# A change to a kernel

A Trainium2 kernel in raw Bass. Each change is traced through the code before it is run; then its result is given, and at the end why.

## The inputs

From the reference program:

~~~python
kernel_name = 'mk_flamingo_gated_d2_seqx_r8_78e6f4'
~~~

The reference program's inputs, by name, type and shape:

~~~text
x: float32 [8, 256, 128]
ctx_1024: float32 [8, 1601, 128]
fside_Bx16xSxS2_0: float32 [8, 16, 256, 1601]
fside_SxS2_0: float32 [256, 1601]
_lenS2: int32 [8]
mask_BxS2_bf0: bool [8, 1601]
g_xattn: float32 [2]
g_ffn: float32 [2]
L0_xattn_Wq: float32 [128, 128]
L0_xattn_bq: float32 [128]
L0_xattn_Wk: float32 [128, 128]
L0_xattn_bk: float32 [128]
L0_xattn_Wv: float32 [128, 128]
L0_xattn_bv: float32 [128]
L0_xattn_Wo: float32 [128, 128]
L0_xattn_bo: float32 [128]
L0_ffn_Wg: float32 [128, 8]
L0_ffn_W1: float32 [8, 128, 256]
L0_ffn_W2: float32 [8, 256, 128]
L1_xattn_ln_g: float32 [128]
L1_xattn_ln_b: float32 [128]
L1_xattn_Wq: float32 [128, 1024]
L1_xattn_bq: float32 [1024]
L1_xattn_Wk: float32 [128, 1024]
L1_xattn_bk: float32 [1024]
L1_xattn_Wv: float32 [128, 1024]
L1_xattn_bv: float32 [1024]
L1_xattn_Wo: float32 [1024, 128]
L1_xattn_bo: float32 [128]
L1_ffn_gate_weight: float32 [32, 128]
L1_ffn_e_score_correction_bias: float32 [32]
L1_ffn_experts_gate_up: float32 [32, 128, 128]
L1_ffn_experts_down: float32 [32, 128, 64]
L1_ffn_shared_gate_w: float32 [128, 128]
L1_ffn_shared_up_w: float32 [128, 128]
L1_ffn_shared_down_w: float32 [128, 128]
~~~

## The kernel

This version passes the check below. Parts that the changes do not touch are left out, as marked.

~~~python
from contextlib import ExitStack
import numpy as np
import concourse.bass as bass
import concourse.mybir as mybir
from concourse.alu_op_type import AluOpType as ALU
ACT = mybir.ActivationFunctionType
AX = mybir.AxisListType
F32 = mybir.dt.float32
F16 = mybir.dt.float16
I32 = mybir.dt.int32
U8 = mybir.dt.uint8
P = 128
B, T, E = 8, 256, 128
S = 1601
H = 16
TT = T // P
NT = B * TT
TOK = B * T
SC = -(-S // P)
FULL = S // P
REST = S - FULL * P
BANK = 512
SPANS = [(o, min(BANK, S - o)) for o in range(0, S, BANK)]
GROUPS = [range(4 * g, min(4 * g + 4, SC)) for g in range(4)]
# ... lines 25 to 35 left out
UB = H * TT
# ... lines 37 to 52 left out
        ins = nc.vector.bn_stats(m.stats[:, k, :], src[:, k, :])
# ... lines 54 to 56 left out
        ins = nc.vector.bn_aggr(m.mv[:, k, :], m.stats[:, k, :])
# ... lines 58 to 64 left out
        ins = nc.vector.tensor_scalar(dst[:, k, :], src[:, k, :], m.mv[:, k, 0:1], m.rstd[:, k:k + 1],
                                      ALU.subtract, ALU.mult)
# ... lines 67 to 71 left out
def block_load(nc, m, s, dram):
    with nc.Block() as block:
# ... lines 74 to 87 left out
        def _(dve):
            dve.wait_ge(s.load, 16 * (1 + len(LOADED)))
            ln_vector(nc, dve, m, s, m.x, m.xn, 0)
            nc.vector.memset(m.xn[:, NT:NT + TT, :], 0.0)
# ... lines 92 to 97 left out
VW = D0 + 1
HEADS = B * H
# ... lines 100 to 105 left out
QUARTERS = 4 * (-(-SC // 2))
MASK_ROUNDS = 4
FAR = 60000.0
SLOT_BANKS = [([0, 4], [1, 5]), ([2, 6], [3, 7]), ([8, 12], [9]), ([10], [11])]
SLOT_ORDER = [[c for bank in banks for c in bank] for banks in SLOT_BANKS]
SLOT_START = [sum(len(x) for x in SLOT_ORDER[:i]) for i in range(4)]
PROB_ORDER = [c for slot in SLOT_ORDER for c in slot]
def key_cols(c, q):
    o = c % 4 // 2 * BANK + c // 4 * P + 32 * q
    return slice(o, o + 32)
def chunks_of(q):
    return [c for c in range(SC) if c % 4 == q]
def block_attention0(nc, m, s, dram):
    with ExitStack() as stack:
        def sb(name, shape, dt=F32):
            return stack.enter_context(nc.sbuf_tensor(name, shape, dt))
        w = Named()
        w.values = sb("a0_values", [P, B, SC, H, VW])
# ... lines 124 to 126 left out
        w.heads = sb("a0_heads", [P, NT, H, VW])
# ... lines 128 to 131 left out
        w.banks = [m.psT[0], m.psT[1], m.psT[2], m.psO]
# ... lines 133 to 135 left out
def tokens(v, tiles_first):
    return v.rearrange("e (b t p) -> e b p t", b=2, t=TT) if tiles_first else v.rearrange("e (b p t) -> e b p t", b=2, t=TT)
# ... lines 138 to 149 left out
def prepare0(nc, m, s, dram, w):
# ... lines 151 to 159 left out
    mask_step, cleared, q_done, padded = (s.sem(f"p0_{n}") for n in ("mask_step", "cleared", "q_done", "padded"))
    per_round = QUARTERS // MASK_ROUNDS
    rounds = [range(r, r + per_round) for r in range(0, QUARTERS, per_round)]
    with ExitStack() as stack:
        def sb(name, shape, dt=F32):
            return stack.enter_context(nc.sbuf_tensor(name, shape, dt))
        ctx, ctxT = sb("p0_ctx", [P, 2, SC, E]), sb("p0_ctxT", [P, 2, KW])
# ... lines 167 to 171 left out
        with nc.Block() as block:
            @block.sync
            def _(sp):
# ... lines 175 to 181 left out
                def load_mask(r):
                    if r > 0:
                        sp.wait_ge(mask_step, 3 * r)
                    for half in range(2):
                        for part in range(2):
                            p0 = 64 * half + 32 * part
                            sp.dma_start(raw[p0:p0 + 32, :, :], dram["mask_t"][32 * half:32 * half + 32,
# ... lines 189 to 203 left out
                for nb in range(B):
                    for q in range(4):
                        sp.wait_ge(kv_free[q], 2 * nb + 2)
                    for r, part in enumerate((0, 1, 0)):
                        sp.dma_start(w.kd[nb, D0 * r:D0 * (r + 1), :, :].rearrange("d h c -> (d h) c"),
                                     kst[:, nb % 2, part, :]).then_inc(keys_stored[nb % 2], 16)
                    if nb + 2 < B:
                        load(nb + 2)
                    if nb == 0:
# ... lines 213 to 217 left out
                        for r, part in enumerate((0, 0, 1)):
                            sp.dma_start(w.qd[D0 * r:D0 * (r + 1), :, :].rearrange("d h t -> (d h) t"),
                                         qst[:, part, :]).then_inc(rows_stored, 16)
# ... lines 221 to 232 left out
            def _(pe):
# ... lines 234 to 248 left out
                def values(nb):
# ... lines 250 to 265 left out
                for nb in range(B):
# ... lines 267 to 269 left out
                    values(nb)
            @block.scalar
            def _(act):
                def take_context(nb, banks):
                    if nb >= 2:
                        act.wait_ge(kv_full, 4 + 8 * (nb - 1))
                    for q in banks:
                        act.wait_ge(t_full, 4 + 4 * nb + q + 1)
                        o, n = PIECE_AT[q], PIECE[q]
                        nc.scalar.copy(ctxT[:, nb % 2, o:o + n], m.psS[:, q * BANK:q * BANK + n]).then_inc(t_free[q], 1)
                def take_values(nb, banks):
                    for q in banks:
                        act.wait_ge(kv_full, 4 + 8 * nb + 4 + q + 1)
                        if q == 0:
                            nc.scalar.copy(w.values[0:REST, nb, FULL, :, 1:VW],
                                 w.banks[0][0:REST, 3 * P:4 * P].rearrange("p (h d) -> p h d", d=D0))
                        dst = w.values[:, nb, 0:FULL, :, :].rearrange("p (i j) h d -> p i j h d", j=4)[:, :, q, :, 1:VW]
                        nc.scalar.copy(dst, w.banks[q][:, 0:3 * P].rearrange("p (i h d) -> p i h d", h=H, d=D0)).then_inc(kv_free[q], 1)
# ... lines 288 to 295 left out
                for q in (0, 1):
                    act.wait_ge(t_full, q + 1)
                    nc.scalar.copy(tokens(xT[:, q * BANK:(q + 1) * BANK], False), tokens(m.psS[:, q * BANK:(q + 1) * BANK], True)).then_inc(t_free[q], 1)
                take_context(0, (0, 1))
                for q in range(4):
                    act.wait_ge(kv_free[q], 1)
                    nc.scalar.copy(qst[:, 0, q * BANK:(q + 1) * BANK], q32[:, q % 2, :]).then_inc(q_hi, 1)
                act.wait_ge(cleared, 3)
# ... lines 304 to 309 left out
            def _(dve):
# ... lines 311 to 317 left out
                def take_values(nb, banks):
                    for q in banks:
                        dve.wait_ge(kv_full, 4 + 8 * nb + 4 + q + 1)
                        if q == 0:
                            nc.vector.tensor_copy(w.values[0:REST, nb, FULL, :, 1:VW],
                                 w.banks[0][0:REST, 3 * P:4 * P].rearrange("p (h d) -> p h d", d=D0))
                        dst = w.values[:, nb, 0:FULL, :, :].rearrange("p (i j) h d -> p i j h d", j=4)[:, :, q, :, 1:VW]
# ... lines 325 to 343 left out
                for q in (2, 3):
                    dve.wait_ge(t_full, q + 1)
                    nc.vector.tensor_copy(tokens(xT[:, q * BANK:(q + 1) * BANK], False), tokens(m.psS[:, q * BANK:(q + 1) * BANK], True)).then_inc(t_free[q], 1)
# ... lines 347 to 356 left out
                dve.wait_ge(cleared, 3)
# ... lines 358 to 364 left out
                        nc.vector.tensor_scalar(pad16[:, :], pad8[:, :], -1.0, None, ALU.mult).then_inc(padded, 1)
                    if 1 <= nb <= len(rounds):
                        mask(nb - 1)
            @block.gpsimd
            def _(pool):
                nc.gpsimd.memset(kst[:, :, :, PIECE[0]:BANK], 0.0).then_inc(cleared, 1)
                nc.gpsimd.memset(w.values[:, :, FULL, :, :], 0.0).then_inc(cleared, 1)
                pool.wait_ge(cleared, 2)
                nc.gpsimd.memset(w.values[0:REST, :, FULL, :, 0:1], 1.0)
                nc.gpsimd.memset(w.values[:, :, 0:FULL, :, 0:1], 1.0).then_inc(cleared, 1)
                nc.gpsimd.memset(w.keys[:, :, :], 0.0).then_inc(zeroed, 1)
                nc.gpsimd.memset(w.queries[:, :, :, :], 0.0).then_inc(zeroed, 1)
                for q in range(4):
                    pool.wait_ge(q_hi, q + 1)
                    nc.gpsimd.tensor_tensor(qst[:, 1, q * BANK:(q + 1) * BANK], q32[:, q % 2, :],
                                            qst[:, 0, q * BANK:(q + 1) * BANK], ALU.subtract).then_inc(q_lo, 1)
def attend0(nc, m, s, dram, w):
    a_full, a_read, max_done, b_full = (s.sem(f"a0_{n}") for n in ("a_full", "a_read", "max_done", "b_full"))
    exp_done, pv_done, out_taken = (s.sem(f"a0_{n}") for n in ("exp_done", "pv_done", "out_taken"))
    fold_full, fold_taken, max_out = (s.sem(f"a0_{n}") for n in ("fold_full", "fold_taken", "max_out"))
    const_loaded, mask_loaded, cleared, clamped = (
        s.sem(f"a0_{n}") for n in ("const_loaded", "mask_loaded", "cleared", "clamped"))
    max_stored = [s.sem(f"a0_max_stored{i}") for i in range(2)]
    GROUP_LOADS = 16 * 6
    with ExitStack() as stack:
        def sb(name, shape, dt=F32):
# ... lines 391 to 401 stand in the diff
        AHEAD0 = 3
        ITERATIONS = range(-AHEAD0, HEADS + 2)
        with nc.Block() as block:
            @block.sync
            def _(sp):
                def give_max(n):
                    buf, hh = place(n)
                    sp.wait_ge(max_done, n + 1)
                    if n >= 2:
                        sp.wait_ge(max_stored[n % 2], 32 * (n // 2))
                    sp.dma_start(w.md[n % 4].rearrange("(p t) -> p t", t=TT), lowest[:, n % 4, :]).then_inc(max_out, 16)
                    sp.wait_ge(max_out, 16 * (n + 1))
                    for p0 in (0, 64):
                        r = p0 + MAX_ROW
                        sp.dma_start(queries[r:r + 1, buf, hh, :], w.md[n % 4:n % 4 + 1, :]).then_inc(max_stored[n % 2], 16)
                sp.dma_start(mask[:, :, :, :], dram["attn_mask"]).then_inc(mask_loaded, 16)
                sp.dma_start(stackq[:, :], dram["stackq"]).then_inc(const_loaded, 16)
                sp.dma_start(fold[:, :], dram["fold0"]).then_inc(const_loaded, 16)
                for it in ITERATIONS:
                    g = it // 4 + 2
                    if it >= 0 and it % 4 < 2 and g < GROUPS0:
                        if g >= KEPT0:
                            last = 4 * (g - KEPT0) + 3
                            sp.wait_ge(b_full, 4 * last + 4)
                            sp.wait_ge(a_full, 8 * last + 8)
                            sp.wait_ge(max_stored[last % 2], 32 * (last // 2 + 1))
# ... lines 428 to 432 left out
                    if 0 <= it + AHEAD0 < HEADS:
                        give_max(it + AHEAD0)
            @block.tensor
            def _(pe):
                def forward(n, i):
                    buf, hh = place(n)
# ... lines 439 to 444 left out
                    r, o = slice(64 * (j % 2), 64 * (j % 2) + 64), j // 2 * BANK
                    for q in range(4):
                        tokens = queries[r, buf, hh, :].rearrange("p (s t) -> p s t", t=TT)[:, 32 * q:32 * q + 32, t]
                        ins = nc.tensor.matmul(psA[i % 2][32 * q:32 * q + 32, 0:PIECE[j]], tokens,
                                               keys[r, 4 * buf + hh, o:o + PIECE[j]], start=True, stop=True,
                                               skip_group_check=True)
                    ins.then_inc(a_full, 1)
                def backward(n, sl):
                    buf, hh = place(n)
                    k = 4 * n + sl
                    if k >= 2:
                        pe.wait_ge(exp_done, k - 1)
                    region = 2 * BANK * (sl % 2)
                    chunks = [(x, bank, SLOT_BANKS[sl][bank][x]) for x in range(2) for bank in range(2)
                              if x < len(SLOT_BANKS[sl][bank])]
                    for x, bank, c in chunks:
                        r, o = slice(64 * bank, 64 * bank + 64), region + bank * BANK + x * T
                        for q in range(4):
                            nc.tensor.matmul(m.psS[32 * q:32 * q + 32, o:o + T], stackq[r, :],
                                             w.mask_t[r, c // 2 * 4 + q, :], start=(x == 0), stop=False,
                                             skip_group_check=True)
                    if sl == 0:
                        pe.wait_ge(max_stored[n % 2], 32 * (n // 2 + 1))
                    for x, bank, c in chunks:
                        r, o = slice(64 * bank, 64 * bank + 64), region + bank * BANK + x * T
                        for q in range(4):
# ... lines 471 to 494 stand in the diff
                for it in ITERATIONS:
                    for sl in range(4):
                        if 0 <= it < HEADS:
                            backward(it, sl)
# ... lines 499 to 509 stand in the diff
                def exponent(n, sl):
                    act.wait_ge(b_full, 4 * n + sl + 1)
                    if sl == 0 and n >= 2:
                        act.wait_ge(pv_done, n - 1)
                    count = len(SLOT_ORDER[sl])
                    dst = probs[:, n % 2, SLOT_START[sl]:SLOT_START[sl] + count, :]
                    o = 2 * BANK * (sl % 2)
                    if sl == 3:
                        src = m.psS[:, o:o + 2 * BANK].rearrange("p (c t) -> p c t", c=2)[:, :, 0:T]
                    else:
                        src = m.psS[:, o:o + count * T].rearrange("p (c t) -> p c t", t=T)
                    nc.scalar.activation(dst, src, ACT.Exp).then_inc(exp_done, 1)
                def take_out(n):
# ... lines 523 to 529 stand in the diff
                    dst = w.heads[:, TT * b:TT * b + TT, 4 * g:4 * g + 4, :].rearrange("p t h d -> p h t d")
                    nc.scalar.copy(dst, psF[:, 0:4 * TT * VW].rearrange("p (h t d) -> p h t d", t=TT, d=VW)
                                   ).then_inc(fold_taken, 1)
                for it in ITERATIONS:
# ... lines 534 to 542 stand in the diff
                def row_max(n, i):
                    t, j = i // 4, i % 4
                    dve.wait_ge(a_full, 8 * n + i + 1)
                    nc.vector.tensor_tensor_reduce(junk[:, i % 2, 0:PIECE[j]], psA[i % 2][:, 0:PIECE[j]],
                                                   mask[:, t, j, 0:PIECE[j]], 1.0, LOWEST, ALU.add, ALU.max,
                                                   top[:, n % 2, t, j:j + 1]).then_inc(a_read, 1)
                def negative_max(n):
                    dve.wait_ge(a_read, 8 * n + 8)
                    if n >= 4:
# ... lines 552 to 558 stand in the diff
                for n in range(HEADS):
                    for i in range(8):
                        row_max(n, i)
                    negative_max(n)
def finish0(nc, m, s, dram, w):
    normed, turned, taken, out_full = (s.sem(f"f0_{n}") for n in ("normed", "turned", "taken", "out_full"))
    steps = s.sem("f0_steps")
    with ExitStack() as stack:
        def sb(name, shape, dt=F32):
            return stack.enter_context(nc.sbuf_tensor(name, shape, dt))
        rec, out = sb("f0_rec", [P, NT, H]), sb("f0_out", [P, NT, E])
        oT, tmp = sb("f0_oT", [P, TOK]), sb("f0_tmp", [P, NT, E])
        with nc.Block() as block:
            @block.tensor
            def _(pe):
                def turn(q):
                    pe.wait_ge(normed, q + 1)
                    for k in range(4 * q, 4 * q + 4):
                        ins = nc.tensor.transpose(m.psS[:, k * P:(k + 1) * P], out[:, k, :], m.ident[:, :])
                    ins.then_inc(turned, 1)
                def project(q):
                    pe.wait_ge(taken, q + 1)
                    for k in range(4 * q, 4 * q + 4):
                        ins = nc.tensor.matmul(w.banks[q][:, k % 4 * P:(k % 4 + 1) * P], oT[:, k * P:(k + 1) * P],
                                               m.wo0[:, :], start=True, stop=True)
                    ins.then_inc(out_full, 1)
# ... lines 585 to 590 left out
            def _(act):
                for q in range(4):
                    act.wait_ge(turned, q + 1)
                    nc.scalar.copy(oT[:, q * BANK:(q + 1) * BANK], m.psS[:, q * BANK:(q + 1) * BANK]).then_inc(taken, 1)
            @block.vector
            def _(dve):
                step, done = chain(dve, steps)
                step(nc.vector.reciprocal(rec[:, :, :], w.heads[:, :, :, 0]))
                for q in range(4):
                    k = slice(4 * q, 4 * q + 4)
                    o4 = out[:, k, :].rearrange("p k (h d) -> p k h d", d=D0)
                    step(nc.vector.tensor_tensor(o4, w.heads[:, k, :, 1:VW],
# ... lines 603 to 605 left out
                for q in range(4):
                    k = slice(4 * q, 4 * q + 4)
# ... lines 608 to 621 left out
def pe_turn_x(nc, pe, m, normed, turned):
    pe.wait_ge(normed, 1)
    for k in range(NT):
        ins = nc.tensor.transpose(m.psS[:, k * P:(k + 1) * P], m.xn[:, k, :], m.ident[:, :])
        if k in (NT // 2 - 1, NT - 1):
            ins.then_inc(turned, 1)
def block_route0(nc, m, s, dram, load_experts):
    normed, turned, xt_act, xt_dve = (s.sem(f"r0_{n}") for n in ("normed", "turned", "xt_act", "xt_dve"))
    logits_done, exp_done, counts, counted, steps = (s.sem(f"r0_{n}") for n in ("logits", "exp", "counts", "counted", "steps"))
    BITS, STEPS = 30, 6
    with ExitStack() as stack:
        def sb(name, shape, dt=F32):
            return stack.enter_context(nc.sbuf_tensor(name, shape, dt))
        wg = sb("wg", [P, X0])
        probs, ge, flag, val = (sb(n, [P, NT, X0]) for n in ("r0_probs", "r0_ge", "r0_flag", "r0_val"))
        gt, eq, before = (sb(n, [P, NT, X0]) for n in ("r0_gt", "r0_eq", "r0_before"))
# ... lines 638 to 641 left out
        lg = m.psT[2][:, 0:NT * X0].rearrange("p (k e) -> p k e", e=X0)
        rank = lg
        sums = m.psO[:, 0:X0]
# ... lines 645 to 649 left out
        with nc.Block() as block:
# ... lines 651 to 655 left out
            def _(pe):
                pe_turn_x(nc, pe, m, normed, turned)
# ... lines 658 to 670 left out
                nc.tensor.matmul(m.psT[2][:, 0:NT * X0], m.below[:, :], eq2, start=True, stop=False)
                nc.tensor.matmul(m.psT[2][:, 0:NT * X0], m.ones[:, :], before2, start=False, stop=True).then_inc(counted, 1)
            @block.scalar
            def _(act):
                ln_scalar(nc, act, m, s, 1)
                act.wait_ge(turned, 1)
                nc.scalar.copy(m.xT[:, 0:TOK // 2], m.psS[:, 0:TOK // 2]).then_inc(xt_act, 1)
                act.wait_ge(steps, 2)
                nc.scalar.activation(probs[:, :, :], probs[:, :, :], ACT.Exp).then_inc(exp_done, 1)
            @block.vector
            def _(dve):
# ... lines 682 to 684 left out
                dve.wait_ge(turned, 2)
# ... lines 686 to 689 left out
                step(nc.vector.tensor_tensor(probs[:, :, :], lg, over_e(top[:, :]), ALU.subtract))
                dve.wait_ge(exp_done, 1)
                step(nc.vector.tensor_reduce(total[:, :], probs[:, :, :], AX.X, ALU.add))
                step(nc.vector.reciprocal(top[:, :], total[:, :]))
                step(nc.vector.tensor_tensor(probs[:, :, :], probs[:, :, :], over_e(top[:, :]), ALU.mult))
                first = done[0]
                with dve.Fori(0, BITS) as i:
# ... lines 697 to 699 left out
                    nc.vector.tensor_tensor(ge[:, :, :], probs[:, :, :], over_k(candf), ALU.is_ge).then_inc(steps, 1)
# ... lines 701 to 712 left out
                step(nc.vector.tensor_tensor(gt[:, :, :], probs[:, :, :], over_k(curf), ALU.is_gt))
                step(nc.vector.tensor_tensor(eq[:, :, :], probs[:, :, :], over_k(curf), ALU.is_equal))
# ... lines 715 to 730 left out
                step(nc.vector.tensor_tensor(val[:, :, :], probs[:, :, :], flag[:, :, :], ALU.mult))
# ... lines 732 to 737 left out
                nc.vector.tensor_tensor(m.gate[:, :, :], flag[:, :, :], probs[:, :, :], ALU.mult)
def block_experts0(nc, m, s, dram):
# ... lines 740 to 742 left out
    with ExitStack() as stack:
        def sb(name, shape, dt=F32):
            return stack.enter_context(nc.sbuf_tensor(name, shape, dt))
# ... lines 746 to 756 left out
        with nc.Block() as block:
            @block.tensor
            def _(pe):
# ... lines 760 to 771 left out
                def down(blk, e):
# ... lines 773 to 778 left out
                    for k in range(KB):
                        for h in range(2):
                            o = h * BANK + k * P
                            ins = nc.tensor.matmul(m.psT[e % 2][:, k * P:(k + 1) * P], act_out[:, e % 2, o:o + P],
# ... lines 783 to 803 left out
            def _(dve):
                nc.vector.memset(acc[:, :, :], 0.0).then_inc(zeroed, 1)
                dve.wait_ge(zeroed, 1)
                with dve.Fori(0, TOK // BANK) as blk:
                    for e in range(X0):
# ... lines 809 to 811 left out
                        for k in range(KB):
                            tile = acc[:, bass.ds(blk * KB + k, 1), :].rearrange("p a d -> p (a d)")
                            ins = nc.vector.scalar_tensor_tensor(
                                tile, m.psT[e % 2][:, k * P:(k + 1) * P],
# ... lines 816 to 826 left out
KEYS1 = SC * P
# ... lines 828 to 833 left out
def slot_chunks(sl):
    return [c for c in (2 * sl, 2 * sl + 1) if c < SC]
# ... lines 836 to 846 left out
def count_pieces():
    order = [("bias",)] + [("turn", 0, q) for q in range(4)]
    for it in ITERATIONS1:
        for sl in range(SLOTS1):
            if is_pair(it + 2):
                order += [("ahead", it + 2, u, hd) for u in units_ahead(sl) for hd in range(2)]
            if turned_in(it) is not None and 2 <= sl <= 5:
                order.append(("turn", turned_in(it), sl - 2))
            if is_pair(it + 1):
                order += [("value", it + 1, v) for v in VALUES1.get(sl, ())]
            if is_pair(it + 3) and sl == 3:
                order.append(("query", it + 3))
            if is_pair(it + 3) and sl >= 3:
                order += [("key", it + 3, sl - 3, part) for part in range(2)]
            if is_pair(it + 1) and sl == 1:
                order.append(("max", it + 1))
            if is_pair(it - 1) and sl == 3:
                order.append(("sums", it - 1))
            if leaves_in(it) is not None and sl >= 5:
                order.append(("project" if sl == 5 else "leave", leaves_in(it)))
    return {piece: k for k, piece in enumerate(order)}
def block_attention1(nc, m, s, dram):
    with ExitStack() as stack:
        def sb(name, shape, dt=F32):
            return stack.enter_context(nc.sbuf_tensor(name, shape, dt))
# ... lines 872 to 884 left out
        w.ctx, w.c32 = sb("a1_ctx", [P, SC, E]), sb("a1_c32", [P, KEYS1])
        w.chi, w.clo = sb("a1_chi", [P, 2, S], F16), sb("a1_clo", [P, 2, S], F16)
        w.stats, w.mv = sb("a1_stats", [P, SC, 6]), sb("a1_mv", [P, SC, 2])
        w.var, w.rstd, w.moved = sb("a1_var", [P, SC]), sb("a1_rstd", [P, SC]), sb("a1_moved", [P, SC])
# ... lines 889 to 892 left out
        w.values = sb("a1_values", [P, 2, SC, P])
        w.top = sb("a1_top", [P, 2, 2, TT, 4])
        w.low, w.lowT = sb("a1_low", [P, 2, 2, TT, D1], F16), sb("a1_lowT", [P, 2, T], F16)
        w.junk = sb("a1_junk", [P, 4, 404], F16)
        w.probs = sb("a1_probs", [P, RING1, 4, T])
        w.acc = sb("a1_acc", [P, 2, 2, T])
        w.rec, w.inv = sb("a1_rec", [P, 2, 2, TT]), sb("a1_inv", [P, 2, T])
        w.outs, w.outT = sb("a1_outs", [P, 8, T]), sb("a1_outT", [P, T])
        w.ident = sb("a1_ident", [P, P], F16)
        w.near = [m.psS[:, 2 * BANK:3 * BANK], m.psS[:, 3 * BANK:4 * BANK], m.psT[0][:, :], m.psT[1][:, :]]
        w.sums = [m.psT[2], m.psO]
# ... lines 904 to 915 left out
def attention1(nc, m, s, dram, w):
# ... lines 917 to 921 left out
    cleared, lens_step, pad_stored, mask_ready = (
        s.sem(f"a1_{n}") for n in ("cleared", "lens_step", "pad_stored", "mask_ready"))
# ... lines 924 to 926 left out
    b_full, exp_done, pv_done, sum_done = (s.sem(f"a1_{n}") for n in ("b_full", "exp_done", "pv_done", "sum_done"))
    sum_step, r_full, r_taken = (s.sem(f"a1_{n}") for n in ("sum_step", "r_full", "r_taken"))
    rec_done, out_done = (s.sem(f"a1_{n}") for n in ("rec_done", "out_done"))
    at = count_pieces()
    def bank_of(piece):
        return at[piece] % 4
    def uses_of(piece):
        return at[piece] // 4 + 1
    def raw(i):
        return w.probs[:, i, :, :].rearrange("p a t -> p (a t)")
    def weights(i):
        return (w.wk[:, 0, 0, :], w.wk[:, 1, 0, :], w.wv[:, 0, :])[i], (w.wk[:, 0, 1, :], w.wk[:, 1, 1, :], w.wv[:, 1, :])[i]
    with nc.Block() as block:
        @block.sync
        def _(sp):
            def load_context(nb):
                if nb > 0:
                    sp.wait_ge(near_full, at["turn", nb - 1, 3] + 1)
# ... lines 945 to 954 left out
            def load_queries(n):
                if n >= 2:
                    sp.wait_ge(near_full, at["query", n - 2] + 1)
# ... lines 958 to 970 left out
            sp.wait_ge(cleared, 1)
# ... lines 972 to 990 left out
        def _(pe):
            issued = [0]
            def piece(name):
                k = at[name]
# ... lines 995 to 999 left out
            def turn_x(half):
                if half > 0:
                    pe.wait_ge(x_taken, 2)
                for k in range(8):
                    ins = nc.tensor.transpose(m.psS[:, k * P:(k + 1) * P], m.xn[:, 8 * half + k, :], m.ident[:, :])
# ... lines 1005 to 1010 left out
            def turn(nb, q):
                out = piece(("turn", nb, q))
                pe.wait_ge(ln_normed, SC * nb + GROUPS[q][-1] + 1)
# ... lines 1014 to 1017 left out
            def key(n, j, part):
                b, p = n // PER_BATCH, n % PER_BATCH
                out = piece(("key", n, j, part))
# ... lines 1021 to 1024 left out
                for i, (split, moving) in enumerate(((0, hi), (1, hi), (0, lo))):
                    for hd in range(2):
                        c0 = p * P + 64 * hd
                        ins = nc.tensor.matmul(out[64 * hd:64 * hd + 64, 0:width], w.wk[:, part, split, c0:c0 + 64], moving,
                                               start=(i == 0), stop=(i == 2), skip_group_check=True)
                ins.then_inc(near_full, 1)
            def value(n, v):
# ... lines 1032 to 1035 left out
                wh, wl = (w.wv[:, part, p * P:(p + 1) * P] for part in range(2))
# ... lines 1037 to 1043 left out
            def query(n):
# ... lines 1045 to 1047 left out
                for part in range(2):
                    for hd in range(2):
                        c0 = part * P + 64 * hd
                        ins = nc.tensor.matmul(out[64 * hd:64 * hd + 64, part * T:(part + 1) * T], w.wq[:, n % 2, c0:c0 + 64],
                                               m.xT[:, b * T:(b + 1) * T], start=True, stop=True, skip_group_check=True)
                ins.then_inc(near_full, 1)
            def ahead(n, u, hd):
# ... lines 1055 to 1058 left out
                r = slice(64 * hd, 64 * hd + 64)
# ... lines 1060 to 1062 left out
            def turn_max(n):
                out = piece(("max", n))
                pe.wait_ge(max_done, n + 1)
                for t in range(TT):
                    for hd in range(2):
                        ins = nc.tensor.matmul(out[64 * hd:64 * hd + 64, t * P:(t + 1) * P], w.low[:, n % 2, hd, t, :],
                                               w.ident[:, :], start=True, stop=True, skip_group_check=True)
                ins.then_inc(near_full, 1)
            def scores(n, sl):
                b, k = n // PER_BATCH, SLOTS1 * n + sl
                pe.wait_ge(exp_done, k)
# ... lines 1074 to 1078 left out
                for x, c in enumerate(slot_chunks(sl)):
                    cols = slice(c * P, (c + 1) * P)
                    def add(hd, keys, queries, first):
                        r, o = slice(64 * hd, 64 * hd + 64), hd * BANK + x * T
                        return nc.tensor.matmul(m.psS[:, o:o + T], keys[r, cols], queries[r, :],
                                                start=(first and x == 0), stop=False, skip_group_check=True)
# ... lines 1085 to 1093 left out
            def weigh(n, sl):
                k = SLOTS1 * n + sl
                if sl == 0:
                    for v in range(4):
                        pe.wait_ge(near_free[bank_of(("value", n, v))], uses_of(("value", n, v)))
                    if n >= 2:
                        pe.wait_ge(out_done, n - 1)
                pe.wait_ge(exp_done, k + 1)
                for x, c in enumerate(slot_chunks(sl)):
                    for hd in range(2):
                        ins = nc.tensor.matmul(w.sums[n % 2][64 * hd:64 * hd + 64, 0:T],
                                               w.values[:, n % 2, c, 64 * hd:64 * hd + 64],
                                               w.probs[:, k % RING1, 2 * hd + x, :], start=(c == 0), stop=(c == SC - 1),
                                               skip_group_check=True)
                ins.then_inc(pv_done, 1)
            def total(n):
                pe.wait_ge(sum_done, SLOTS1 * (n + 1))
                out = piece(("sums", n))
                for hd in range(2):
                    for t in range(TT):
                        for part in range(2):
                            o = t * P + 64 * part
                            ins = nc.tensor.matmul(out[64 * part:64 * part + 64, hd * TT + t:hd * TT + t + 1],
                                                   w.acc[:, n % 2, hd, o:o + 64], m.ones[:, 0:1],
                                                   start=(hd == 0 and t == 0), stop=True, skip_group_check=True)
                ins.then_inc(near_full, 1)
            def spread(n):
                pe.wait_ge(rec_done, n + 1)
                for t in range(TT):
                    for hd in range(2):
                        ins = nc.tensor.matmul(w.sums[n % 2][64 * hd:64 * hd + 64, T + t * P:T + (t + 1) * P],
                                               w.rec[:, n % 2, hd, t:t + 1].to_broadcast([P, 64]), m.ident[:, :],
                                               start=False, stop=True, skip_group_check=True)
# ... lines 1127 to 1133 left out
            def leave(b):
                out = piece(("leave", b))
                pe.wait_ge(near_free[bank_of(("project", b))], uses_of(("project", b)))
                for t in range(TT):
# ... lines 1138 to 1146 left out
            for it in ITERATIONS1:
                for sl in range(SLOTS1):
# ... lines 1149 to 1161 left out
                    if is_pair(it + 3) and sl >= 3:
                        for part in range(2):
                            key(it + 3, sl - 3, part)
                    if is_pair(it + 1) and sl == 1:
                        turn_max(it + 1)
                    if sl == 0 and is_pair(it - 1):
                        weigh(it - 1, SLOTS1 - 1)
                    if sl > 0 and is_pair(it):
                        weigh(it, sl - 1)
# ... lines 1171 to 1179 left out
        def _(act):
            def take(name):
                act.wait_ge(near_full, at[name] + 1)
                return w.near[bank_of(name)]
            def exponent(n, sl):
# ... lines 1185 to 1191 left out
                dst = w.probs[:, k % RING1, :, :].rearrange("p (h x) t -> p h x t", h=2)[:, :, 0:count, :]
                nc.scalar.activation(dst, src, ACT.Exp).then_inc(exp_done, 1)
            def take_x(half):
                act.wait_ge(x_full, half + 1)
                o = half * 8 * P
# ... lines 1197 to 1211 left out
            def take_turned(nb, q):
# ... lines 1213 to 1218 left out
                if nb >= 2:
                    act.wait_ge(near_full, at["value", PER_BATCH * (nb - 1) - 1, 3] + 1)
# ... lines 1221 to 1224 left out
            def take_value(n, v):
# ... lines 1226 to 1230 left out
                nc.scalar.copy(w.values[0:r, n % 2, c0:c1, :], src[0:r, 0:(c1 - c0) * P]
                               .rearrange("p (c d) -> p c d", d=P)).then_inc(near_free[bank_of(("value", n, v))], 1)
            def key_hi(n, j):
# ... lines 1234 to 1237 left out
                nc.scalar.copy(w.khi[:, n % KEPT1, o:o + width], w.kt[:, o:o + width]).then_inc(k_hi, 1)
            def query_hi(n):
# ... lines 1240 to 1242 left out
                nc.scalar.copy(w.qhi[:, n % KEPT1, :], w.q32[:, :]).then_inc(q_hi, 1)
            def take_max(n):
                src = take(("max", n))
                nc.scalar.copy(w.lowT[:, n % 2, :], src[:, 0:T]).then_inc(near_free[bank_of(("max", n))], 1)
            def take_inverse(n):
# ... lines 1248 to 1250 left out
                nc.scalar.copy(w.inv[:, n % 2, :], w.sums[n % 2][:, T:2 * T]).then_inc(r_taken, 1)
# ... lines 1252 to 1259 left out
            for i in range(3):
                nc.scalar.copy(weights(i)[0], raw(i)).then_inc(w_hi, 1)
            deviation(0)
            take_bias()
            normalise(0, range(SC))
            for q in range(4):
                take_turned(0, q)
            act.wait_ge(cleared, 4)
# ... lines 1268 to 1294 left out
        def _(dve):
            def take(name):
                dve.wait_ge(near_full, at[name] + 1)
                return w.near[bank_of(name)]
            def take_x(half):
                dve.wait_ge(x_full, half + 1)
                o = half * 8 * P + BANK
                nc.vector.tensor_scalar(m.xT[:, o:o + BANK], m.psS[:, BANK:2 * BANK], w.gain[:, :], w.shift[:, :],
                                        ALU.mult, ALU.add).then_inc(x_taken, 1)
            def statistics(nb, chunks):
# ... lines 1305 to 1310 left out
                if chunks[-1] == SC - 1:
                    ins.then_inc(ln_step, 1)
            def variance(nb):
                dve.wait_ge(ln_step, 5 * nb + 1)
                for c in range(SC):
# ... lines 1316 to 1319 left out
            def inverse(nb):
                dve.wait_ge(ln_root, nb + 1)
                if nb > 0:
                    dve.wait_ge(ln_normed, SC * nb)
# ... lines 1324 to 1349 left out
            def rotate(n, j):
                o, width = QUARTER_AT[j], QUARTER[j]
                straight, crossed = (take(("key", n, j, part)) for part in range(2))
# ... lines 1353 to 1370 left out
            def rotate_query(n):
# ... lines 1372 to 1375 left out
                for part, table in enumerate((w.qcos, w.qsin)):
                    ins = nc.vector.scalar_tensor_tensor(w.qt[:, part, :], src[:, part * T:(part + 1) * T],
                                                         w.bq[:, n % PER_BATCH, part:part + 1], table[:, :],
                                                         ALU.add, ALU.mult)
                ins.then_inc(near_free[bank_of(name)], 1)
            def invert_sums(n):
# ... lines 1382 to 1384 left out
                nc.vector.reciprocal(w.rec[:, n % 2, :, :].rearrange("p h t -> p (h t)"), src[:, 0:2 * TT]
# ... lines 1386 to 1388 left out
            def divide(n):
                b, p = n // PER_BATCH, n % PER_BATCH
                dve.wait_ge(r_taken, n + 1)
                if p == 0 and b > 0:
                    dve.wait_ge(near_full, at["project", b - 1] + 1)
                nc.vector.tensor_tensor(w.outs[:, p, :], w.sums[n % 2][:, 0:T], w.inv[:, n % 2, :],
                                        ALU.mult).then_inc(out_done, 1)
            def take_left(b):
                name = ("leave", b)
                src = take(name)
                xs = m.x[:, b * TT:(b + 1) * TT, :]
# ... lines 1400 to 1412 left out
            statistics(0, range(SC))
# ... lines 1414 to 1440 left out
        def _(pool):
# ... lines 1442 to 1466 left out
            def add_up(n, sl):
                k = SLOTS1 * n + sl
                pool.wait_ge(exp_done, k + 1)
                src = w.probs[:, k % RING1, :, :].rearrange("p (h x) t -> p h x t", h=2)
                acc = w.acc[:, n % 2, :, :]
                if sl == 0:
                    if n >= 2:
                        pool.wait_ge(near_full, at["sums", n - 2] + 1)
# ... lines 1475 to 1483 left out
            nc.gpsimd.memset(w.shut[:, :, :], 0.0).then_inc(cleared, 1)
            nc.gpsimd.memset(w.khi[:, :, S:KEYS1], 0.0).then_inc(cleared, 1)
            nc.gpsimd.memset(w.klo[:, :, S:KEYS1], 0.0).then_inc(cleared, 1)
            nc.gpsimd.memset(w.values[:, :, FULL, :], 0.0).then_inc(cleared, 1)
# ... lines 1488 to 1504 left out
def block_route1(nc, m, s, dram, load_experts):
    normed, turned, xt_act, xt_dve = (s.sem(f"r1_{n}") for n in ("normed", "turned", "xt_act", "xt_dve"))
    logits_done, sig_done, steps, loaded = (s.sem(f"r1_{n}") for n in ("logits", "sig", "steps", "loaded"))
    with ExitStack() as stack:
        def sb(name, shape, dt=F32):
            return stack.enter_context(nc.sbuf_tensor(name, shape, dt))
# ... lines 1511 to 1517 left out
        lg = m.psT[2][:, :].rearrange("p (k e) -> p k e", e=X1)
        def over_e(ap):
            return ap.to_broadcast([P, NT, X1])
        with nc.Block() as block:
# ... lines 1522 to 1527 left out
            def _(pe):
                pe_turn_x(nc, pe, m, normed, turned)
# ... lines 1530 to 1536 left out
            def _(act):
                ln_scalar(nc, act, m, s, 4)
                act.wait_ge(turned, 1)
                nc.scalar.copy(m.xT[:, 0:TOK // 2], m.psS[:, 0:TOK // 2]).then_inc(xt_act, 1)
# ... lines 1541 to 1543 left out
            def _(dve):
                ln_vector(nc, dve, m, s, m.x, m.xn, 4)
                nc.vector.memset(total[:, :], 0.0).then_inc(normed, 1)
                dve.wait_ge(turned, 2)
# ... lines 1548 to 1587 left out
def block_experts1(nc, m, s, dram):
    N = PAIRS + 1
    KB = BANK // P
    loaded, weights_turned, weights_ready, mixed = (s.sem(f"e1_{n}") for n in ("loaded", "turned", "ready", "mixed"))
    projected, silu_done = s.sem("e1_projected"), s.sem("e1_silu")
    inner_done, out_full, added = (s.from_one(f"e1_{n}") for n in ("inner_done", "out_full", "added"))
    with ExitStack() as stack:
        def sb(name, shape, dt=F32):
            return stack.enter_context(nc.sbuf_tensor(name, shape, dt))
# ... lines 1597 to 1608 left out
        banks = [(m.psS[:, 0:BANK], m.psS[:, BANK:2 * BANK], m.psT[0][:, :]),
                 (m.psS[:, 2 * BANK:3 * BANK], m.psS[:, 3 * BANK:4 * BANK], m.psT[1][:, :])]
        with nc.Block() as block:
            @block.tensor
            def _(pe):
# ... lines 1614 to 1618 left out
                def up(blk, p):
# ... lines 1620 to 1628 left out
                    tokens = bass.ds(blk * BANK, BANK)
                    nc.tensor.matmul(weight, spread[:, p, :], c_hi[:, tokens], start=True, stop=False)
                    nc.tensor.matmul(weight, spread[0:X1, p, :], c_lo[:, tokens],
                                     start=False, stop=True).then_inc(projected, 1)
                def down(blk, p):
# ... lines 1634 to 1636 left out
                    for k in range(KB):
                        ins = nc.tensor.matmul(m.psO[:, k * P:(k + 1) * P], inner[:, p % 2, k * P:(k + 1) * P],
                                               wdown[:, p, :], start=(p == 0 and k == 0), stop=(p == N - 1),
                                               skip_group_check=True)
# ... lines 1641 to 1648 left out
            def _(act):
                act.wait_ge(weights_turned, 1)
                nc.scalar.copy(c_hi[0:X1, :], m.psS[0:X1, :]).then_inc(weights_ready, 1)
# ... lines 1652 to 1657 left out
            def _(dve):
# ... lines 1659 to 1661 left out
                with dve.Fori(0, TOK // BANK) as blk:
# ... lines 1663 to 1673 left out
                                                ALU.mult).then_inc(inner_done, 1)
                    dve.wait_ge(out_full, 1 + turn(blk, N))
                    xs = m.x[:, bass.ds(blk * KB, KB), :]
                    nc.vector.scalar_tensor_tensor(xs, m.psO[:, :].rearrange("p (k d) -> p k d", d=E),
                                                   m.gates[:, 3:4], xs, ALU.mult, ALU.add).then_inc(added, 1)
                dve.wait_ge(added, 1 + TOK // BANK)
def build(nc, dram):
    with ExitStack() as stack:
        def sb(name, shape, dt=F32):
            return stack.enter_context(nc.sbuf_tensor(name, shape, dt))
        def sem(name):
            return stack.enter_context(nc.semaphore(name))
        to_prime = []
        def from_one(name, start=1):
            to_prime.append((sem(name), start))
            return to_prime[-1][0]
        m, s = Named(), Named()
        m.s = s
        s.sem, s.from_one, s.to_prime = sem, from_one, to_prime
        s.load, s.ln, s.ln_sqrt, s.tanh = (sem(n) for n in ("load", "ln", "ln_sqrt", "tanh"))
        s.stored, s.passed, s.weights = (sem(n) for n in ("stored", "passed", "weights"))
        m.x, m.xn = sb("x", [P, NT, E]), sb("xn", [P, NT + TT, E])
        m.stats, m.mv = sb("stats", [P, NT, 6]), sb("mv", [P, NT, 2])
        m.var, m.rstd = sb("var", [P, NT]), sb("rstd", [P, NT])
        m.ident, m.below, m.ones = (sb(n, [P, P]) for n in ("ident", "below", "ones"))
        m.earlier, m.weight8 = sb("earlier", [P, GR, GR]), sb("weight8", [P, X0])
# ... lines 1700 to 1707 stand in the diff
        m.bv0, m.bo0 = sb("bv0", [P, E]), sb("bo0", [P, E])
        m.gate = sb("gate", [P, NT, X0])
        m.combine = sb("combine", [P, NT, X1])
        m.loaded = dict(ident=m.ident[:, :], below=m.below[:, :],
                        earlier=m.earlier[:, :, :], weight8=m.weight8[:, :], scanreset=m.scanreset[:, :], ones=m.ones[:, :], gates=m.gates[:, :],
                        wq0=m.wq0[:, :], wk0=m.wk0[:, :], wv0=m.wv0[:, :],
                        wo0=m.wo0[:, :], bk0=m.bk0[:, :], bv0=m.bv0[:, :], bo0=m.bo0[:, :])
        d = dram
        m.source = dict(ident=d["ident"], below=d["below"], earlier=d["earlier"],
                        weight8=d["weight8"], scanreset=d["scanreset"], ones=d["ones"],
                        gates=d["gates"].to_broadcast([P, 4]),
                        wq0=d["wq0"], wk0=d["wk0"], wv0=d["wv0"], wo0=d["wo0"], bk0=d["bk0"],
                        bv0=d["bv0"].to_broadcast([P, E]), bo0=d["bo0"].to_broadcast([P, E]))
        block_load(nc, m, s, dram)
        block_attention0(nc, m, s, dram)
        m.xT = sb("xT", [P, TOK])
        block_experts0(nc, m, s, dram)
        block_attention1(nc, m, s, dram)
        block_experts1(nc, m, s, dram)
        with nc.Block() as block:
            @block.sync
            def _(sp):
                sp.dma_start(dram["out"].rearrange("b (t p) d -> p (b t) d", p=P), m.x[:, :, :]).then_inc(s.stored, 16)
                sp.wait_ge(s.stored, 16)
def constants():
# ... lines 1733 to 1739 left out
    return dict(
# ... lines 1741 to 1746 left out
        earlier=np.broadcast_to((np.arange(GR)[None, :] < np.arange(GR)[:, None]).astype(f), (P, GR, GR)).copy(),
        weight8=np.broadcast_to(np.arange(X0, 0, -1).astype(f), (P, X0)).copy(),
# ... lines 1749 to 1754 left out
        fold0=(p[:, None] % 32 == np.arange(VW)[None, :]).astype(f),
        key_rows=key_rows(),
        scanreset=np.broadcast_to((np.arange(NT * X1) % X1 != 0).astype(f), (P, NT * X1)).copy(),
# ... lines 1758 to 1763 left out
def by_piece(a):
    out = np.zeros((len(a), 4, BANK), a.dtype)
    for c in range(SC):
        out[:, c % 4, c // 4 * P:c // 4 * P + rows(c)] = a[:, c * P:c * P + rows(c)]
    return out
def by_quarter(a):
    out = np.zeros((2 * QUARTERS * 32, T), a.dtype)
    out[0:S] = a.T.reshape(S, TT, P).transpose(0, 2, 1).reshape(S, T)
# ... lines 1772 to 1790 left out
def kernel(**inputs):
# ... lines 1792 to 1795 left out
    arrays.update(
        x=a["x"], ctx=a["ctx_1024"], mask_t=by_quarter(a["fside_SxS2_0"]),
        attn_mask=by_piece(a["fside_SxS2_0"]).reshape(TT, P, 4, BANK).transpose(1, 0, 2, 3),
        pad=by_chunk(a["mask_BxS2_bf0"]),
        gates=np.stack([a["g_xattn"], a["g_ffn"]], axis=1).reshape(1, 4),
# ... lines 1801 to 1804 left out
        wk1=a["L1_xattn_Wk"], wk1x=a["L1_xattn_Wk"][:, np.arange(H * D1) ^ 1], wv1=a["L1_xattn_Wv"], wq1=query_weights(a), bk1=np.stack([by_pair(a["L1_xattn_bk"]), by_pair(a["L1_xattn_bk"])[np.arange(P) ^ 1]], axis=2),
        bq1=np.stack([by_pair(a["L1_xattn_bq"]), by_pair(a["L1_xattn_bq"])[np.arange(P) ^ 1]], axis=2), wo1=a["L1_xattn_Wo"].reshape(8, P, E).transpose(1, 0, 2),
# ... lines 1807 to 1824 left out
~~~

## The check

Each version is built for the chip and then run in the instruction-level simulator with its race detector on. The run must end, and the outputs must be finite and agree with the reference within bounds. A version can fail by a data race, a semaphore race, a deadlock, NaN or inf, wrong values, a read of memory that it has not written, or a refusal by the build. The simulator fills memory that was never written with NaN and refuses most reads of bytes that still belong to an earlier tile. The race detector takes semaphore waits and drains, with what follows from them, as order. Queue order serves between TensorE's matmuls and transposes, except in the row-tile case below; on another engine it does not order a compute instruction's write after an earlier compute instruction's read, whatever the distance. It also counts as data races, when nothing orders them, two engines on one PSUM bank and 32-partition quadrant, reads included; two matmuls from different row tiles of one tiling mode into one bank and quadrant; and two Pool instructions in which different Q7 cores both read or both write the same 16 partitions, the cores being counted from each operand's start partition. A wait on an engine's compute instruction covers its earlier compute instructions. Most reads of SBUF or PSUM bytes last written under another tensor's name are refused, padding included.

## Change 1, to the kernel above

~~~diff
--- before.py
+++ after.py
@@ -391,11 +391,11 @@
             return stack.enter_context(nc.sbuf_tensor(name, shape, dt))
         mask = sb("a0_mask", [P, TT, 4, BANK])
         probs = sb("a0_probs", [P, 2, SC, T])
-        turned = sb("a0_turned", [P, 8, T])
+        turned = sb("a0_turned", [P, 8, 2, T])
         junk, top = sb("a0_junk", [P, 2, BANK], F16), sb("a0_top", [P, 2, TT, 4])
         lowest = sb("a0_lowest", [P, 4, TT], F16)
         stackq, fold = sb("a0_stackq", [P, 32], F16), sb("a0_fold", [P, VW])
-        psA, psF, psO = [m.psT[0], m.psT[1]], m.psT[2], m.psO
+        psA, psF, psO = [m.psT[0], m.psT[1]], m.psT[2][:, T:2 * T], [m.psT[2], m.psO]
         keys, queries = w.keys, w.queries
         def place(n):
             return n // 4 % KEPT0, n % 4
@@ -471,24 +471,29 @@
                             ins = nc.tensor.matmul(m.psS[32 * q:32 * q + 32, o:o + T], keys[r, 4 * buf + hh, key_cols(c, q)],
                                                    queries[r, buf, hh, :], start=False, stop=True, skip_group_check=True)
                     ins.then_inc(b_full, 1)
-                def weigh(n, part):
+                def weigh(n, sl):
                     b, h = n // H, n % H
-                    if part == 0 and n > 0:
+                    if sl == 0 and n > 0:
                         pe.wait_ge(out_taken, n)
-                    pe.wait_ge(exp_done, 4 * n + 2 * part + 2)
-                    for at in (range(0, SLOT_START[2]) if part == 0 else range(SLOT_START[2], SC)):
-                        ins = nc.tensor.matmul(psO[32 * (at % 4):32 * (at % 4) + VW, 0:T], w.values[:, b, PROB_ORDER[at], h, :],
-                                               probs[:, n % 2, at, :], start=(at < 4), stop=False, skip_group_check=True)
-                    if part == 1:
+                    pe.wait_ge(exp_done, 4 * n + sl + 1)
+                    for at in range(SLOT_START[sl], SLOT_START[sl] + len(SLOT_ORDER[sl])):
+                        for half in range(2):
+                            r, o = slice(64 * half, 64 * half + 64), 32 * (at % 4)
+                            ins = nc.tensor.matmul(psO[half][o:o + VW, 0:T], w.values[r, b, PROB_ORDER[at], h, :],
+                                                   probs[r, n % 2, at, :], start=(at < 4), stop=False,
+                                                   skip_group_check=True)
+                    if sl == 3:
                         ins.then_inc(pv_done, 1)
                 def gather(gr):
                     pe.wait_ge(out_taken, 4 * gr + 4)
                     pe.wait_ge(fold_taken, gr)
                     for hh in range(4):
-                        tokens = turned[:, (4 * gr + hh) % 8, :].rearrange("p (s t) -> p s t", t=TT)
+                        tokens = turned[:, (4 * gr + hh) % 8, :, :].rearrange("p z (s t) -> p z s t", t=TT)
                         for t in range(TT):
                             o = (TT * hh + t) * VW
-                            ins = nc.tensor.matmul(psF[:, o:o + VW], tokens[:, :, t], fold[:, :], start=True, stop=True)
+                            for z in range(2):
+                                ins = nc.tensor.matmul(psF[:, o:o + VW], tokens[:, z, :, t], fold[:, :], start=(z == 0),
+                                                       stop=(z == 1))
                     ins.then_inc(fold_full, 1)
                 pe.wait_ge(const_loaded, 32)
                 pe.wait_ge(cleared, 1)
@@ -499,11 +504,9 @@
                         if 0 <= it + AHEAD0 < HEADS:
                             forward(it + AHEAD0, 2 * sl)
                             forward(it + AHEAD0, 2 * sl + 1)
-                        if sl == 1 and 0 <= it - 1 < HEADS:
-                            weigh(it - 1, 1)
-                        if sl == 3 and 0 <= it < HEADS:
-                            weigh(it, 0)
-                        if sl == 3 and it >= 4 and it % 4 == 0:
+                        if 0 <= it - 1 < HEADS:
+                            weigh(it - 1, sl)
+                        if sl == 2 and it >= 5 and it % 4 == 1:
                             gather(it // 4 - 1)
             @block.scalar
             def _(act):
@@ -523,7 +526,7 @@
                     act.wait_ge(pv_done, n + 1)
                     if n >= 8:
                         act.wait_ge(fold_full, n // 4 - 1)
-                    nc.scalar.copy(turned[:, n % 8, :], psO[:, 0:T]).then_inc(out_taken, 1)
+                    nc.scalar.copy(turned[:, n % 8, :, :], m.psX[:, :, 0:T]).then_inc(out_taken, 1)
                 def take_heads(gr):
                     b, g = gr // NG0, gr % NG0
                     act.wait_ge(fold_full, gr + 1)
@@ -534,9 +537,9 @@
                     for sl in range(4):
                         if 0 <= it < HEADS:
                             exponent(it, sl)
-                        if sl == 1 and 0 <= it - 1 < HEADS:
+                        if sl == 3 and 0 <= it - 1 < HEADS:
                             take_out(it - 1)
-                        if sl == 1 and it >= 5 and it % 4 == 1:
+                        if sl == 3 and it >= 5 and it % 4 == 1:
                             take_heads(it // 4 - 1)
             @block.vector
             def _(dve):
@@ -552,7 +555,7 @@
                         dve.wait_ge(max_out, 16 * (n - 3))
                     nc.vector.tensor_reduce(lowest[:, n % 4, :], top[:, n % 2, :, :], AX.X, ALU.max,
                                             negate=True).then_inc(max_done, 1)
-                nc.vector.memset(psO[:, :], 0.0).then_inc(cleared, 1)
+                nc.vector.memset(m.psX[:, :, :], 0.0).then_inc(cleared, 1)
                 dve.wait_ge(mask_loaded, 16)
                 nc.vector.tensor_scalar(mask[:, :, :, :], mask[:, :, :, :], FAR, -FAR, ALU.min, ALU.max).then_inc(clamped, 1)
                 dve.wait_ge(clamped, 1)
@@ -1700,8 +1703,10 @@
         m.scanreset = sb("scanreset", [P, NT * X1])
         m.gates = sb("gates", [P, 4])
         m.psS = stack.enter_context(nc.psum_tensor("psS", [P, 4 * BANK], F32))
-        m.psT = [stack.enter_context(nc.psum_tensor(f"psT{i}", [P, BANK], F32)) for i in range(3)]
-        m.psO = stack.enter_context(nc.psum_tensor("psO", [P, BANK], F32))
+        m.psT = [stack.enter_context(nc.psum_tensor(f"psT{i}", [P, BANK], F32)) for i in range(2)]
+        m.psX = stack.enter_context(nc.psum_tensor("psX", [P, 2, BANK], F32))
+        m.psT.append(m.psX[:, 0, :])
+        m.psO = m.psX[:, 1, :]
         m.psM = m.psO[:, 2 * D1:2 * D1 + T]
         m.wq0, m.wk0, m.wv0, m.wo0 = (sb(n, [P, P]) for n in ("wq0", "wk0", "wv0", "wo0"))
         m.bk0 = sb("bk0", [P, 1])
~~~

### Trace

1. The hunks, in order.
   - `turned` grows from [P, 8, T] to [P, 8, 2, T]. `psF` becomes `m.psT[2][:, T:2 * T]`, and `psO` becomes the pair `[m.psT[2], m.psO]`.
   - `weigh` is now called once per slot. It splits the contraction into rows 0-63 and 64-127, one half to each bank of `psO`. `gather` sums the two halves `z`.
   - The PE loop calls `weigh(it - 1, sl)` in every slot, and `gather(it // 4 - 1)` at sl 2 of it % 4 == 1.
   - `take_out` copies both banks from `m.psX[:, :, 0:T]`.
   - ACT's `take_out` and `take_heads` move from sl 1 to sl 3.
   - DVE's memset covers all of `psX`.
   - In `build`, three `psT` tensors and `psO` become two `psT` tensors and `psX` [P, 2, BANK]. `m.psT[2]` is bank 0 of `psX` and `m.psO` is bank 1.

2. PSUM space and views. `psS` takes 4 banks, two `psT` take 2 and `psX` takes 2, which is 8 as before. `m.psT[2]` is now an access pattern and not a tensor. Its printed uses are slices such as `m.psT[2][:, 0:NT * X0]` and `w.sums[n % 2][..., 0:T]`, and slicing an access pattern is ordinary. `m.psM = m.psO[:, 2 * D1:2 * D1 + T]` slices it the same way. This closes.

3. SBUF. `turned` goes from 8·256·4 = 8192 to 16384 bytes per partition, so growth is 8 KiB. Several tensors live at that point are in left-out lines, so the total cannot be formed.

4. Sizes. The heads cover E = 128 with H = 16, so D0 is 8 and VW is 9. SLOT_ORDER has lengths 4, 4, 3, 2, so SLOT_START is 0, 4, 8, 11 and SC is 13. Slot 3 therefore holds at = 11 and 12, in output quadrants 3 and 0.

5. Row tiles in `weigh`. Do the two halves meet in one bank? Half 0 always writes `psO[0]` (bank 0 of `psX`) from rows 0-63; half 1 always writes `psO[1]` (bank 1) from rows 64-127. Each bank sees one row tile, so the row-tile hazard does not arise between them. The operands `w.values[r, ...]` and `probs[r, ...]` start on the same partition, 0 or 64. `start=(at < 4)` opens each quadrant of each bank once. This closes.

6. Waits in `weigh`. `weigh(n, sl)` waits `exp_done` at 4n+sl+1, which is exactly `exponent(n, sl)`. At it = n+1 the PE has already issued `backward(n, 3)`, so the exponent can run. `probs` is reused by `exponent(n, 0)` behind `pv_done` at n-1, which is incremented by `weigh(n-2, 3)`. At it = n the PE issues `weigh(n-1, ·)`, and `weigh(n-2, 3)` was issued at it = n-1. There is no cycle here.

7. Accumulation bits. The narrowed `psF` shares bank 0 of `psX` with `psO[0]`. First trip: it = 5, sl 2. The PE issues `weigh(4, 2)` and then `gather(0)`, and at sl 3 it issues `weigh(4, 3)`. `gather` runs `start=(z == 0)` on all 128 output partitions of bank 0. The Trainium skill's PSUM page says that such a matmul clears the written bits over the whole 2 KiB bank in every quadrant that it writes. The page warns that the next matmul without the flag then overwrites instead of adding, and that no error is raised.

8. Consequence of step 7. `weigh(4, 3)` issues at = 11 and 12 with `start=False`. In bank 0 the bits of columns 0:T in quadrants 3 and 0 are clear, because `gather` sets bits only in columns from 256 up. The earlier sums of rows 0-63 in those two quadrants are replaced. Head 4 loses chunk contributions to both the values and the column of ones, and this recurs at it = 9, 13, ..., 125. At it = 129 no `weigh` is running. These values would be finite but wrong.

9. Bank sharing between PE and ACT. `take_heads` reads `psF[:, 0:4 * TT * VW]`, which is columns 256 to 327 of bank 0 on all partitions. Which PE writes to bank 0 are ordered against it? ACT at it = 5, sl 3 issues `exponent(5, 3)`, then `take_out(4)` behind `pv_done` 5, then `take_heads(0)` behind `fold_full` 1. `weigh(4, 3)` precedes `pv_done` 5, so the earlier side is ordered.

10. Later side. The next PE writer of bank 0 is `weigh(5, 0)`, at it = 6, sl 0. It waits `out_taken` 5, which `take_out(4)` itself increments, and `exp_done` 21, which is `exponent(5, 0)`. Before it, `backward(6, 0)` has k = 24 and waits `exp_done` 23, which is `exponent(5, 2)`. All of these are ACT instructions issued before `take_heads(0)`.

11. Could another wait on the PE cover the read? `take_heads` increments only `fold_taken`. The only printed PE wait on it is in `gather`, `pe.wait_ge(fold_taken, gr)`, and for gr = 1 that comes at it = 9. The `max_stored` wait in `backward(6, 0)` follows the DVE and SP chain, which waits on `a_full`, `a_read` and DMA and not on ACT's copies. The forwards beside it write `psA`, whose readers are DVE row maxima; the opening lines of `forward` are left out, but no printed ACT instruction after `take_heads(0)` signals anything before `exponent(6, 0)`. That exponent needs `b_full` 25, raised by `backward(6, 0)`, and the PE first needs its `exp_done` 25 at `backward(6, 2)`, k = 26, two slots after `weigh(5, 0)`.

12. So when `take_out(4)` completes, `weigh(5, 0)` may write columns 0:256 of bank 0 in all four quadrants while ACT's `take_heads(0)` reads columns 256 to 327 of that bank. The columns are disjoint, but the PSUM page counts bank and quadrant, not address, and the check counts such a pair as a data race. Before the change `psF` had `m.psT[2]` to itself, so the read met no PE write to that bank except `gather`, which waits on `fold_taken`.

13. Remaining places. `take_out(n)` reads both banks behind `pv_done` n+1. `weigh(n+1, 0)` waits `out_taken` n+1, and `gather` at it = 5 waits `out_taken` 4, already met by `weigh(4, 0)`. The reuse of `turned` at n = 8 waits `fold_full` 1, raised at it = 5 while `take_out(8)` is at it = 9. The memset covers the unused rows of both banks before `cleared`. For deadlock, `gather(0)` needs only heads up to 3, and `take_heads(0)` at it = 5 needs the `gather` of the same iteration at sl 2, so no cycle appears.

14. Weighing. There are two faults from one cause, the sharing of bank 0 by `psF` and `psO[0]`. The cleared bits of step 8 spoil the sums in program order at it = 5, but show only when the outputs are compared. The unordered read and write of step 12 come at the end of it = 5 and the start of it = 6, and no printed wait orders them on any schedule, so the detector meets them during the run. `gather` also lacks `skip_group_check`, so a refusal over the open group is possible, though its rule is not printed. The forecast is a data race on a PSUM bank, with wrong values behind it.

Verdict before the run: it fails with a data race (chance of passing: 3 in 100).

### Result

The version failed with a data race.

~~~text
PsumBankConflict: PSUM bank conflict (core 0): PE WRITE(psX) and the earlier Activation READ(psX) both use PSUM bank 6, partitions 0-31, and nothing orders them: the earlier instruction is Activation instruction #110 and engine PE is only synchronized with Activation instructions through #109.
Prior Instruction I-25961 : ACT TensorCopy wait:S[a0_fold_full]>=1 out=[dt.float32@a0_heads_set:[[2304, 128], [9, 4], [144, 2], [1, 9]]] in=[dt.float32@psX_set+256:[[1024, 128], [1, 72]]]  update:S[a0_fold_taken]++1
Current Instruction I-3484 :  PE Matmult wait:S[a0_exp_done]>=21 out=[dt.float32@psX_set:[[1024, 9], [1, 256]]] in=[dt.float32@a0_probs_set+3328:[[6656, 64], [1, 256]], dt.float32@a0_values_set+45:[[14976, 64], [1, 9]]] start_tensor_calc=True stop_tensor_calc=False tile_size=(64, 32) tile_position=(0, 0) 
~~~

## Trying a fix

Steps 8 and 12 found it: the Activation read of `psX` from column 256, signalling `a0_fold_taken`, is `take_heads(0)`; the PE write waiting `a0_exp_done` 21 is `weigh(5, 0)`. This repair puts `gather` outside every open sum and holds `weigh` until `fold_taken`, with `take_heads` early enough.

~~~diff
--- before.py
+++ after.py
@@ -476,4 +476,5 @@
                     if sl == 0 and n > 0:
                         pe.wait_ge(out_taken, n)
+                        pe.wait_ge(fold_taken, n // 4)
                     pe.wait_ge(exp_done, 4 * n + sl + 1)
                     for at in range(SLOT_START[sl], SLOT_START[sl] + len(SLOT_ORDER[sl])):
@@ -505,8 +506,8 @@
                             forward(it + AHEAD0, 2 * sl)
                             forward(it + AHEAD0, 2 * sl + 1)
+                        if sl == 0 and it >= 5 and it % 4 == 1:
+                            gather(it // 4 - 1)
                         if 0 <= it - 1 < HEADS:
                             weigh(it - 1, sl)
-                        if sl == 2 and it >= 5 and it % 4 == 1:
-                            gather(it // 4 - 1)
             @block.scalar
             def _(act):
@@ -540,5 +541,5 @@
                         if sl == 3 and 0 <= it - 1 < HEADS:
                             take_out(it - 1)
-                        if sl == 3 and it >= 5 and it % 4 == 1:
+                        if sl == 0 and it >= 5 and it % 4 == 1:
                             take_heads(it // 4 - 1)
             @block.vector
~~~

At it = 5, `gather(0)` follows `take_out(3)` and precedes `weigh(4, 0)`, which waits for `take_heads(0)`. No sum is open when the bits are cleared, and the read is ordered. ACT reaches `take_heads(0)` after `exponent(5, 0)`, whose `backward(5, 0)` is already issued, so no cycle appears. At it = 129 `gather(31)` needs only `take_out(127)`. The remaining risk is a fault in later blocks that the early stop hid. Chance of passing: 88 in 100.

The patched version passed the check.

The simulator confirms the ordering; it did not run a chip, and no run tested the `gather` move or the `fold_taken` wait alone. The patch cures both faults: the fold's clear falls between two heads' sums, and its read precedes the next `weigh`. The first `weigh` of heads 4, 8, ..., 124 now waits until ACT has read the fold. `gather`'s own `fold_taken` wait is now covered by `weigh(4 * gr, 0)`.

## Why change 1 failed

The deciding rule is bank and quadrant, not address; the check and the Trainium skill's PSUM page agree on it. Before the change `psF` had a bank without `weigh`, and `gather`, its only writer in the loop, waited on `fold_taken`. By that page a chip could be harmed too: accesses that overlap in time raise `PSUM_COLLISION` and a colliding read mostly returns wrong data (not run).

The trace in hindsight. Steps 9 to 12 hold and decided it, down to the pair of instructions. Of the two steps named at the head of the fix, step 12 found the reported race and step 8 the second fault, which the message does not report. Step 14's doubt that a missing `skip_group_check` might bring a refusal is settled: the failing version was built and ran to the race, and the patched version passed without the flag. The second fault, `gather` with `start=(z == 0)` clearing the bits under head 4's open sums, agrees with the PSUM page but was not run by itself. Step 3 left the SBUF total open; the build settled it.

To carry over. When a change puts two PSUM buffers into one bank, check that any two accesses by different engines to one quadrant of that bank, reads included and whichever buffer they name, are ordered by waits or by what follows from them. Check also that no `start` flag falls in a quadrant where the other buffer's sums are still open.
